# Redistribution of the last rotary-embedding sums and low-part splits between the Pool and Vector engines at the end of the QKV stage, with an early activation-table warm-up

A Trainium2 kernel in raw Bass, reviewed for correctness before it was run.

## The reference

~~~python
import numpy as np
import jax
import jax.numpy as jnp
def _softmax(x, axis=-1):
    return jax.nn.softmax(x, axis=axis)
def _gelu(x):
    return jax.nn.gelu(x, approximate=True)
def _silu(x):
    return jax.nn.silu(x)
def _sigmoid(x):
    return jax.nn.sigmoid(x)
def _layernorm(x, axis=-1, eps=1e-05):
    m = jnp.mean(x, axis=axis, keepdims=True)
    v = jnp.var(x, axis=axis, keepdims=True)
    return (x - m) / jnp.sqrt(v + eps)
def _scatter_add(tgt, idx, src, axis=0):
    return tgt.at[idx].add(src)
def _segment_sum(src, seg, n):
    return jax.ops.segment_sum(src, seg, n)
kernel_name = 'mk_prb_d2_jaxref_r8_9050da'
def setup_inputs(seed: int=0):
    np.random.seed(seed)
    _w = jnp.asarray
    def _L0_attn_setup():
        import jax, jax.numpy as jnp
        import numpy as np
        N_HEADS = 32
        N_KV_HEADS = 8
        DIM = 512
        HEAD_DIM = DIM // N_HEADS
        N_REP = N_HEADS // N_KV_HEADS
        ROPE_THETA = 10000.0
        def _apply_rope(x):
            seq = x.shape[2]
            hd = x.shape[-1]
            inv_freq = 1.0 / ROPE_THETA ** (jnp.arange(0, hd, 2, dtype=jnp.float32) / hd)
            angles = jnp.arange(seq, dtype=jnp.float32)[:, None] * inv_freq[None, :]
            cos = jnp.cos(angles)[None, None]
            sin = jnp.sin(angles)[None, None]
            x1 = x[..., 0::2]
            x2 = x[..., 1::2]
            r1 = x1 * cos - x2 * sin
            r2 = x1 * sin + x2 * cos
            return jnp.stack([r1, r2], axis=-1).reshape(x.shape)
        key = jax.random.key(seed)
        k1, k2, k3 = jax.random.split(key, 3)
        bs, seq = (1, 256)
        x = jax.random.normal(k1, (bs, seq, DIM), dtype=jnp.float32)
        w_qkv = jax.random.normal(k2, (DIM, HEAD_DIM * (N_HEADS + 2 * N_KV_HEADS)), dtype=jnp.float32) * 0.02
        w_o = jax.random.normal(k3, (N_HEADS * HEAD_DIM, DIM), dtype=jnp.float32) * 0.02
        return {'x': x, 'w_qkv': w_qkv, 'w_o': w_o}
    _L0_attn_in = _L0_attn_setup()
    def _L0_ffn_setup():
        import jax, jax.numpy as jnp
        import numpy as np
        B, S, H, I, R = (4, 32, 512, 1792, 4)
        def _anemll_linear(x, w, su, sv):
            w_eff = w * (su @ sv)
            return jnp.einsum('bsh,oh->bso', x, w_eff)
        key = jax.random.key(seed)
        ks = jax.random.split(key, 10)
        sd = 0.02
        return {'x': jax.random.normal(ks[0], (B, S, H), dtype=jnp.float32), 'gate_w': jax.random.normal(ks[1], (I, H), dtype=jnp.float32) * sd, 'gate_su': jax.random.normal(ks[2], (I, R), dtype=jnp.float32) * 0.5, 'gate_sv': jax.random.normal(ks[3], (R, H), dtype=jnp.float32) * 0.5, 'up_w': jax.random.normal(ks[4], (I, H), dtype=jnp.float32) * sd, 'up_su': jax.random.normal(ks[5], (I, R), dtype=jnp.float32) * 0.5, 'up_sv': jax.random.normal(ks[6], (R, H), dtype=jnp.float32) * 0.5, 'down_w': jax.random.normal(ks[7], (H, I), dtype=jnp.float32) * sd, 'down_su': jax.random.normal(ks[8], (H, R), dtype=jnp.float32) * 0.5, 'down_sv': jax.random.normal(ks[9], (R, I), dtype=jnp.float32) * 0.5}
    _L0_ffn_in = _L0_ffn_setup()
    def _L1_attn_setup():
        import jax, jax.numpy as jnp
        import numpy as np
        HDC_DIM = 512
        N_HEADS = 4
        HEAD_DIM = HDC_DIM // N_HEADS
        def _ste_sign(w):
            alpha = jnp.mean(jnp.abs(w), axis=-1, keepdims=True)
            hard = alpha * jnp.sign(w)
            hard = jnp.where(hard == 0, alpha, hard)
            return jax.lax.stop_gradient(hard - w) + w
        key = jax.random.key(seed)
        kx, kq, kk, kv = jax.random.split(key, 4)
        B, T = (4, 256)
        x = jax.random.normal(kx, (B, T, HDC_DIM), dtype=jnp.float32)
        bv_q = jax.random.normal(kq, (N_HEADS, HEAD_DIM), dtype=jnp.float32) * 0.02
        bv_k = jax.random.normal(kk, (N_HEADS, HEAD_DIM), dtype=jnp.float32) * 0.02
        bv_v = jax.random.normal(kv, (N_HEADS, HEAD_DIM), dtype=jnp.float32) * 0.02
        return {'x': x, 'bv_q': bv_q, 'bv_k': bv_k, 'bv_v': bv_v}
    _L1_attn_in = _L1_attn_setup()
    def _L1_ffn_setup():
        import jax, jax.numpy as jnp
        import numpy as np
        DIM = 512
        HID = 1376
        R = 16
        SCALING = 32.0 / 16.0
        def _lora_linear(x, w, a, b):
            base = jnp.einsum('bsd,od->bso', x, w)
            low = jnp.einsum('bsr,or->bso', jnp.einsum('bsd,rd->bsr', x, a), b)
            return base + low * SCALING
        key = jax.random.key(seed)
        ks = jax.random.split(key, 10)
        s_in = 1.0 / np.sqrt(DIM)
        s_hid = 1.0 / np.sqrt(HID)
        return {'x': jax.random.normal(ks[0], (4, 256, DIM), jnp.float32), 'w1': jax.random.normal(ks[1], (HID, DIM), jnp.float32) * s_in, 'w3': jax.random.normal(ks[2], (HID, DIM), jnp.float32) * s_in, 'w2': jax.random.normal(ks[3], (DIM, HID), jnp.float32) * s_hid, 'lora_A1': jax.random.normal(ks[4], (R, DIM), jnp.float32) * s_in, 'lora_B1': jax.random.normal(ks[5], (HID, R), jnp.float32) * 0.02, 'lora_A3': jax.random.normal(ks[6], (R, DIM), jnp.float32) * s_in, 'lora_B3': jax.random.normal(ks[7], (HID, R), jnp.float32) * 0.02, 'lora_A2': jax.random.normal(ks[8], (R, HID), jnp.float32) * s_hid, 'lora_B2': jax.random.normal(ks[9], (DIM, R), jnp.float32) * 0.02}
    _L1_ffn_in = _L1_ffn_setup()
    _d = {'L0_attn_x': _L0_attn_in['x'], 'L0_attn_w_qkv': _L0_attn_in['w_qkv'], 'L0_attn_w_o': _L0_attn_in['w_o'], 'L0_ffn_gate_w': _L0_ffn_in['gate_w'], 'L0_ffn_gate_su': _L0_ffn_in['gate_su'], 'L0_ffn_gate_sv': _L0_ffn_in['gate_sv'], 'L0_ffn_up_w': _L0_ffn_in['up_w'], 'L0_ffn_up_su': _L0_ffn_in['up_su'], 'L0_ffn_up_sv': _L0_ffn_in['up_sv'], 'L0_ffn_down_w': _L0_ffn_in['down_w'], 'L0_ffn_down_su': _L0_ffn_in['down_su'], 'L0_ffn_down_sv': _L0_ffn_in['down_sv'], 'L1_attn_bv_q': _L1_attn_in['bv_q'], 'L1_attn_bv_k': _L1_attn_in['bv_k'], 'L1_attn_bv_v': _L1_attn_in['bv_v'], 'L1_ffn_w1': _L1_ffn_in['w1'], 'L1_ffn_w3': _L1_ffn_in['w3'], 'L1_ffn_w2': _L1_ffn_in['w2'], 'L1_ffn_lora_A1': _L1_ffn_in['lora_A1'], 'L1_ffn_lora_B1': _L1_ffn_in['lora_B1'], 'L1_ffn_lora_A3': _L1_ffn_in['lora_A3'], 'L1_ffn_lora_B3': _L1_ffn_in['lora_B3'], 'L1_ffn_lora_A2': _L1_ffn_in['lora_A2'], 'L1_ffn_lora_B2': _L1_ffn_in['lora_B2']}
    _x0 = _d['L0_attn_x']
    _d['L0_attn_x'] = jax.random.normal(jax.random.fold_in(jax.random.key(seed), 1), (2, 512, 512), dtype=_x0.dtype)
    del _x0
    return _d
def reference(L0_attn_x, L0_attn_w_qkv, L0_attn_w_o, L0_ffn_gate_w, L0_ffn_gate_su, L0_ffn_gate_sv, L0_ffn_up_w, L0_ffn_up_su, L0_ffn_up_sv, L0_ffn_down_w, L0_ffn_down_su, L0_ffn_down_sv, L1_attn_bv_q, L1_attn_bv_k, L1_attn_bv_v, L1_ffn_w1, L1_ffn_w3, L1_ffn_w2, L1_ffn_lora_A1, L1_ffn_lora_B1, L1_ffn_lora_A3, L1_ffn_lora_B3, L1_ffn_lora_A2, L1_ffn_lora_B2):
    def _L0_attn_ref(x, w_qkv, w_o):
        import jax, jax.numpy as jnp
        import numpy as np
        N_HEADS = 32
        N_KV_HEADS = 8
        DIM = 512
        HEAD_DIM = DIM // N_HEADS
        N_REP = N_HEADS // N_KV_HEADS
        ROPE_THETA = 10000.0
        def _apply_rope(x):
            seq = x.shape[2]
            hd = x.shape[-1]
            inv_freq = 1.0 / ROPE_THETA ** (jnp.arange(0, hd, 2, dtype=jnp.float32) / hd)
            angles = jnp.arange(seq, dtype=jnp.float32)[:, None] * inv_freq[None, :]
            cos = jnp.cos(angles)[None, None]
            sin = jnp.sin(angles)[None, None]
            x1 = x[..., 0::2]
            x2 = x[..., 1::2]
            r1 = x1 * cos - x2 * sin
            r2 = x1 * sin + x2 * cos
            return jnp.stack([r1, r2], axis=-1).reshape(x.shape)
        bs, seq, _ = x.shape
        qkv = x @ w_qkv
        q_sz = N_HEADS * HEAD_DIM
        kv_sz = N_KV_HEADS * HEAD_DIM
        xq = qkv[..., :q_sz].reshape(bs, seq, N_HEADS, HEAD_DIM).transpose(0, 2, 1, 3)
        xk = qkv[..., q_sz:q_sz + kv_sz].reshape(bs, seq, N_KV_HEADS, HEAD_DIM).transpose(0, 2, 1, 3)
        xv = qkv[..., q_sz + kv_sz:].reshape(bs, seq, N_KV_HEADS, HEAD_DIM).transpose(0, 2, 1, 3)
        xq = _apply_rope(xq)
        xk = _apply_rope(xk)
        keys = jnp.repeat(xk, N_REP, axis=1)
        values = jnp.repeat(xv, N_REP, axis=1)
        scale = 1.0 / jnp.sqrt(jnp.float32(HEAD_DIM))
        scores = jnp.einsum('bhsd,bhtd->bhst', xq, keys) * scale
        causal = jnp.tril(jnp.ones((seq, seq), dtype=bool))[None, None]
        scores = jnp.where(causal, scores, -jnp.inf)
        probs = jax.nn.softmax(scores, axis=-1)
        out = jnp.einsum('bhst,bhtd->bhsd', probs, values)
        out = out.transpose(0, 2, 1, 3).reshape(bs, seq, N_HEADS * HEAD_DIM)
        return out @ w_o
    def _L0_ffn_ref(x, gate_w, gate_su, gate_sv, up_w, up_su, up_sv, down_w, down_su, down_sv):
        import jax, jax.numpy as jnp
        import numpy as np
        B, S, H, I, R = (4, 32, 512, 1792, 4)
        def _anemll_linear(x, w, su, sv):
            w_eff = w * (su @ sv)
            return jnp.einsum('bsh,oh->bso', x, w_eff)
        a = _anemll_linear(x, gate_w, gate_su, gate_sv)
        b = _anemll_linear(x, up_w, up_su, up_sv)
        d = jax.nn.silu(a) * b
        return _anemll_linear(d, down_w, down_su, down_sv)
    def _L1_attn_ref(x, bv_q, bv_k, bv_v):
        import jax, jax.numpy as jnp
        import numpy as np
        HDC_DIM = 512
        N_HEADS = 4
        HEAD_DIM = HDC_DIM // N_HEADS
        def _ste_sign(w):
            alpha = jnp.mean(jnp.abs(w), axis=-1, keepdims=True)
            hard = alpha * jnp.sign(w)
            hard = jnp.where(hard == 0, alpha, hard)
            return jax.lax.stop_gradient(hard - w) + w
        B, T, D = x.shape
        H, HD = (N_HEADS, HEAD_DIM)
        scale = HD ** (-0.5)
        q_bind = _ste_sign(bv_q)
        k_bind = _ste_sign(bv_k)
        v_bind = _ste_sign(bv_v)
        xh = x.reshape(B, T, H, HD)
        Q = xh * q_bind
        K = xh * k_bind
        V = xh * v_bind
        scores = jnp.einsum('bthd,bshd->bhts', Q, K) * scale
        causal = jnp.tril(jnp.ones((T, T), dtype=bool))
        attn = jnp.where(causal, jax.nn.sigmoid(scores * 4.0), 0.0)
        out = jnp.einsum('bhts,bshd->bthd', attn, V)
        return out.reshape(B, T, D)
    def _L1_ffn_ref(x, w1, w3, w2, lora_A1, lora_B1, lora_A3, lora_B3, lora_A2, lora_B2):
        import jax, jax.numpy as jnp
        import numpy as np
        DIM = 512
        HID = 1376
        R = 16
        SCALING = 32.0 / 16.0
        def _lora_linear(x, w, a, b):
            base = jnp.einsum('bsd,od->bso', x, w)
            low = jnp.einsum('bsr,or->bso', jnp.einsum('bsd,rd->bsr', x, a), b)
            return base + low * SCALING
        h1 = _lora_linear(x, w1, lora_A1, lora_B1)
        h3 = _lora_linear(x, w3, lora_A3, lora_B3)
        g = jax.nn.silu(h1) * h3
        return _lora_linear(g, w2, lora_A2, lora_B2)
    x = L0_attn_x
    xn = _layernorm(x, axis=-1)
    x = x + _L0_attn_ref(xn, L0_attn_w_qkv, L0_attn_w_o) + _L0_ffn_ref(xn, L0_ffn_gate_w, L0_ffn_gate_su, L0_ffn_gate_sv, L0_ffn_up_w, L0_ffn_up_su, L0_ffn_up_sv, L0_ffn_down_w, L0_ffn_down_su, L0_ffn_down_sv)
    xn = _layernorm(x, axis=-1)
    x = x + _L1_attn_ref(xn, L1_attn_bv_q, L1_attn_bv_k, L1_attn_bv_v) + _L1_ffn_ref(xn, L1_ffn_w1, L1_ffn_w3, L1_ffn_w2, L1_ffn_lora_A1, L1_ffn_lora_B1, L1_ffn_lora_A3, L1_ffn_lora_B3, L1_ffn_lora_A2, L1_ffn_lora_B2)
    return x
_drawn_inputs = setup_inputs
def setup_inputs(seed=0):
    import zlib
    import numpy as np
    out = dict(_drawn_inputs(seed))
    spreads = {}
    factors = {}
    for name, (base, spread) in spreads.items():
        noise = np.random.default_rng([zlib.crc32(name.encode()), seed]).standard_normal(out[name].shape)
        drawn = base * np.exp(spread * noise) if base else spread * noise
        out[name] = jnp.asarray(drawn.astype(out[name].dtype))
    for name, factor in factors.items():
        out[name] = (out[name] * factor).astype(out[name].dtype)
    return out
~~~

## The kernel before

This version passed the check below.

Parts that the change does not touch are left out, as marked.

~~~python
import concourse.bass as bass
from concourse import mybir
from contextlib import ExitStack
import numpy as np
F32 = mybir.dt.float32
F32R = mybir.dt.float32r
ALU = mybir.AluOpType
ACT = mybir.ActivationFunctionType
AXX = mybir.AxisListType.X
P = 128
B, S, D = 2, 512, 512
T = B * S
NT = T // P
NJ = S // P
NC = D // P
HEADS, KV, HD = 32, 8, 16
REP = HEADS // KV
FR = HD // 2
GROUPS = B * KV
STK = 3 * HD + 1
H1 = 4
EPS = 1e-5
NEG = -1.0e30
QW = (HEADS + 2 * KV) * HD
CH0, CH1 = 1792 // P, 11
STEPS = 16 * CH0
# ... lines 27 to 37 left out
class Norm:
    def __init__(self, nc, ctx, tag, src, dst, need, bank, ident, xT_hi, xT_lo, side="left"):
        sb = lambda n, s, d=F32: ctx.enter_context(nc.sbuf_tensor(f"{tag}_{n}", s, d, side=side))
        sem = lambda n: nc.alloc_semaphore(f"{tag}_{n}")
        self.src, self.dst, self.need, self.bank = src, dst, need, bank
        self.stats = sb("stats", [P, NT, 6])
        self.mv = sb("mv", [P, NT, 2])
        self.std = sb("std", [P, NT])
        self.rstd = sb("rstd", [P, NT])
        self.ident, self.xT_hi, self.xT_lo = ident, xT_hi, xT_lo
# ... lines 48 to 55 left out
    def dve_stats(self, dve, t):
        dve.wait_ge(*self.need(t))
        dve.bn_stats(self.stats[:, t, :], self.src[:, t, :]).then_inc(self.raw, 1)
        dve.wait_ge(self.raw, t + 1)
        dve.bn_aggr(self.mv[:, t, :], self.stats[:, t, :]).then_inc(self.stat, 1)
    def act_std(self, act, t):
        act.wait_ge(self.stat, t + 1)
        act.activation(self.std[:, t:t + 1], self.mv[:, t, 1:2], ACT.Sqrt, bias=EPS, scale=1.0).then_inc(self.stdd, 1)
    def dve_norm(self, dve, t):
        dve.wait_ge(self.stdd, t + 1)
        dve.reciprocal(self.rstd[:, t:t + 1], self.std[:, t:t + 1]).then_inc(self.rst, 1)
        dve.wait_ge(self.rst, t + 1)
        dve.tensor_scalar(self.dst[:, t, :], self.src[:, t, :], self.mv[:, t, 0:1], self.rstd[:, t:t + 1],
                          ALU.subtract, ALU.mult).then_inc(self.normed, 1)
    def pe_transpose(self, pe, t, bank_used_by):
        pe.wait_ge(self.normed, t + 1)
# ... lines 72 to 80 left out
    def dve_lo(self, dve, t):
        dve.wait_ge(self.hi, t + 1)
        dve.tensor_tensor(self.xT_lo[:, :, t * P:(t + 1) * P], self.bank(t)[:, :].rearrange("p (c s) -> p c s", c=NC),
                          f32(self.xT_hi[:, :, t * P:(t + 1) * P]), ALU.subtract).then_inc(self.lo, 1)
def stack_hi(act, stack, raw, cols, loaded, value, done):
    act.wait_ge(loaded, value)
    act.activation(stack[:, cols], raw[:, cols], ACT.Copy).then_inc(done, 1)
def stack_lo(dve, stack, raw, left, right, hi_done, value, done):
    dve.wait_ge(hi_done, value)
    for rows, cols in ((slice(64, 96), left), (slice(32, 64), right)):
        if cols.stop > cols.start:
            dve.tensor_tensor(stack[rows, cols], raw[rows, cols], f32(stack[rows, cols]), ALU.subtract).then_inc(done, 1)
class Up:
    def __init__(self, nc, ctx, tag, n, combine, banks, w_dram, xT_hi, xT_lo, lr, hid, early):
        sb = lambda nm, s, d=F32: ctx.enter_context(nc.sbuf_tensor(f"{tag}_{nm}", s, d))
        sem = lambda nm: nc.alloc_semaphore(f"{tag}_{nm}")
# ... lines 97 to 147 left out
    def pool_lo(self, pool, o, k):
        pool.wait_ge(self.whi, 2 * o + k + 1)
        pool.tensor_tensor(self.half(self.w_lo[:, o % 2], k), self.half(self.w_eff, k), f32(self.half(self.w_hi[:, o % 2], k)),
                           ALU.subtract).then_inc(self.wlo, 1)
    def pe_product(self, pe, o, b, k, c):
        more = o + 1 < self.n
# ... lines 154 to 195 left out
    def act_tanh(self, act, o, b):
        act.wait_ge(self.mm, 4 * o + 2 * b + 1)
        if o >= 1:
            act.wait_ge(self.u, 2 * (o - 1) + b + 1)
        act.activation(self.th[:, b, :], self.product_bank(o, b, 0)[:, :], ACT.Tanh, scale=0.5).then_inc(self.tanh, 1)
    def dve_gate(self, dve, o, b):
        dve.wait_ge(self.tanh, 2 * o + b + 1)
        if o >= 1:
            dve.wait_ge(self.h, 2 * (o - 1) + b + 1)
        dve.scalar_tensor_tensor(out=self.ut[:, b, :], in0=self.th[:, b, :], scalar=1.0,
                                 in1=self.product_bank(o, b, 0)[:, :], op0=ALU.add, op1=ALU.mult).then_inc(self.u, 1)
    def dve_hidden(self, dve, o, b):
        dve.wait_ge(self.mm, 4 * o + 2 * b + 2)
# ... lines 209 to 213 left out
class Down:
    AHEAD = 3
    def __init__(self, nc, ctx, tag, n, combine, bank, w_dram, lr, hid, ends, early, small, acc, between=0):
        sb = lambda nm, s, d=F32: ctx.enter_context(nc.sbuf_tensor(f"{tag}_{nm}", s, d))
        sem = lambda nm: nc.alloc_semaphore(f"{tag}_{nm}")
# ... lines 219 to 266 left out
    def dve_wlo(self, dve, o):
        if o in self.lo_home:
            dve.wait_ge(*self.lo_home[o])
        dve.wait_ge(self.whi, o + 1)
        dve.tensor_tensor(self.low(o), self.w_eff[:, :], f32(self.w_hi[:, o, :]), ALU.subtract).then_inc(self.wlo, 1)
    def act_hhi(self, act, b, o):
        k = self.n * b + o
# ... lines 274 to 281 left out
    def pool_hlo(self, pool, b, o):
        k = self.n * b + o
        pool.wait_ge(self.hhi, k + 1)
        pool.tensor_tensor(self.h_lo[:, k % 2, :], self.hid[:, o, b * S:(b + 1) * S], f32(self.h_hi[:, k % 2, :]),
                           ALU.subtract).then_inc(self.hlo, 1)
    def pe_chunk(self, pe, b, o):
        k = self.n * b + o
# ... lines 289 to 321 left out
def qkv_stage(nc, e, d, att):
    with ExitStack() as ctx:
        sb = lambda n, s, dt=F32: ctx.enter_context(nc.sbuf_tensor(n, s, dt))
        sem = lambda n: nc.alloc_semaphore(n)
# ... lines 326 to 334 left out
        sb("stacks_kept", [P, 10 * D])
        prod = sb("rope_products", [P, 2, 4, S])
        rot = sb("rope_sum", [P, 2, 2, S])
        cos, sin = e.cos, e.sin
        x_loaded = [sem(f"x_loaded{t}") for t in range(NJ)] + [sem("x_second_batch_loaded")] * NJ
        norm = Norm(nc, ctx, "norm0", x_sb, x_sb, lambda t: (x_loaded[t], 16), lambda t: e.bank[4 + t % NJ], e.ident,
                    e.xT_hi, e.xT_lo)
        w_loaded = [sem(f"wqkv_loaded{c}") for c in range(NC)]
        consts = sem("rope_tables_loaded")
        lr_in, lr_hi = sem("lr0_loaded"), e.lr0_hi
        lr_lo, products, stored = e.lr0_lo, e.rope_products, e.rope_stored
        w_hi_ready, w_lo_ready, w_lo_last = sem("wqkv_hi_ready"), sem("wqkv_lo_ready"), sem("wqkv_lo_last_ready")
        v_mm, v_rows, v_ones = sem("v_mm"), sem("v_rows_copied"), sem("v_ones")
        v_row = w_raw[:, :, :].rearrange("p c n -> p (c n)")[:, 4 * S:6 * S].rearrange("p (b s) -> p b s", b=B)
        pair_mm, summed, hi_ready, lo_ready = sem("pair_mm"), sem("rope_summed"), sem("rope_hi_ready"), sem("rope_lo_ready")
        up = att.up
        IDENTITY_PRODUCTS = (2, 3, 2, 7)
        pairs = [(0, 0), (0, 1), (0, 2), (1, 1), (1, 2), (1, 0)]
        rows = [KV * FR, P, P]
        cols = [None, ((P, 2 * P), (3 * P, 4 * P)), ((2 * P, 3 * P), (4 * P, 5 * P))]
        def half_of(n, part):
            bank = 2 * (n % 2)
            return e.bank[bank][KV * FR * part:KV * FR * (part + 1), :] if pairs[n][1] == 0 else e.bank[bank + part][:, :]
        def sync(sp):
            sp.dma_start(e.ident[:, :], d["ident"]).then_inc(e.ident_in, 16)
            for t in range(NJ):
                sp.dma_start(x_sb[:, t, :], d["x"][t * P:(t + 1) * P, :]).then_inc(x_loaded[t], 16)
            for c in range(NC):
                sp.dma_start(w_raw[:, c, :], d["w_qkv"][c * P:(c + 1) * P, :]).then_inc(w_loaded[c], 16)
            sp.dma_start(x_sb[:, NJ:, :], d["x"][S:].rearrange("(t p) n -> p t n", p=P)).then_inc(x_loaded[NJ], 16)
            sp.dma_start(cos[:, :], d["cos"]).then_inc(consts, 16)
            sp.dma_start(sin[:, :], d["sin"]).then_inc(consts, 16)
            sp.dma_start(lr_raw[:, :], d["lr0"]).then_inc(lr_in, 16)
            sp.dma_start(e.mask[:, :], d["mask"]).then_inc(e.mask_in, 16)
            for o in range(2):
                sp.dma_start(e.up0_raw[0][:, o], d["w_gate_up0"][o]).then_inc(e.up0_raw[1][o], 16)
            def store_pair(n):
                b, k = pairs[n]
                sp.wait_ge(lo_ready, n + 1)
                dst = [e.k_hi, e.k_lo] if k == 0 else [e.q_hi, e.q_lo]
                h0, nh = (0, KV) if k == 0 else (16 * (k - 1), 16)
                for part, src in enumerate((rot_hi, rot_lo)):
                    for r in range(2):
                        sp.dma_start(dst[part][b, r, :, h0:h0 + nh, :].rearrange("f h s -> h f s"),
                                     f32(src[n][0:rows[k], r, :])).then_inc(stored[n % 2], 16)
            for n in range(3):
                store_pair(n)
            sp.wait_ge(stored[0], 128)
            sp.wait_ge(stored[1], 64)
            att.load_stack(sp, 0)
            store_pair(3)
            att.load_stack(sp, 1)
            store_pair(4)
            att.load_stack(sp, 2)
            store_pair(5)
        def gpsimd(pool):
            for b in range(B):
                pool.memset(e.v[:, b], 1.0).then_inc(v_ones, 1)
            pool.wait_ge(w_hi_ready, 1)
            pool.tensor_tensor(w_lo[:, :, 0:P], w_raw[:, :, 0:P], f32(w_hi[:, :, 0:P]), ALU.subtract).then_inc(w_lo_ready, 1)
            for c in range(NC - 1):
                pool.wait_ge(w_hi_ready, c + 2)
                pool.tensor_tensor(w_lo[:, c, P:], w_raw[:, c, P:], f32(w_hi[:, c, P:]), ALU.subtract).then_inc(w_lo_ready, 1)
            def rest(n):
                R = rows[pairs[n][1]]
                pool.wait_ge(hi_ready, n + 1)
                if n == 2:
                    pool.wait_ge(stored[0], 64)
                if n == 5:
                    pool.wait_ge(lo_ready, 5)
                pool.tensor_tensor(rot_lo[n][0:R], rot[0:R, n % 2], f32(rot_hi[n][0:R]), ALU.subtract).then_inc(lo_ready, 1)
            for n, (b, k) in enumerate(pairs):
                pool.wait_ge(products, 4 * (n + 1))
                if n >= 2:
                    pool.wait_ge(lo_ready, n - 1)
                R = rows[k]
                pool.tensor_tensor(rot[0:R, n % 2, 0, :], prod[0:R, n % 2, 0, :], prod[0:R, n % 2, 1, :],
                                   ALU.subtract).then_inc(summed, 1)
                pool.tensor_tensor(rot[0:R, n % 2, 1, :], prod[0:R, n % 2, 2, :], prod[0:R, n % 2, 3, :],
                                   ALU.add).then_inc(summed, 1)
                if 1 <= n <= 3:
                    rest(n - 1)
                if n == 2:
                    pool.wait_ge(lo_ready, 2)
                    att.key_ones(pool)
                if n == 3:
                    for k in range(2):
                        up.pool_lo(pool, 0, k)
            rest(5)
        def scalar(act):
            def split_keys():
                for c in range(NC):
                    act.wait_ge(w_loaded[c], 16)
                act.activation(w_hi[:, :, 0:P], w_raw[:, :, 0:P], ACT.Copy).then_inc(w_hi_ready, 1)
            norm.act_std(act, 0)
            norm.act_std(act, 1)
            norm.act_std(act, 2)
            norm.act_hi(act, 0)
            norm.act_std(act, 3)
            norm.act_hi(act, 1)
            norm.act_hi(act, 2)
            split_keys()
            norm.act_hi(act, 3)
            for c in range(NC):
                act.activation(w_hi[:, c, P:], w_raw[:, c, P:], ACT.Copy).then_inc(w_hi_ready, 1)
            for t in range(NJ, NT):
                norm.act_std(act, t)
            act.wait_ge(v_ones, B)
            def copy_rows(b):
                act.wait_ge(v_mm, b + 1)
                act.activation(v_row[:, b, :], e.bank[6 + b][:, :], ACT.Copy).then_inc(v_rows, 1)
            def place_values(b):
                act.wait_ge(norm.transposed, NT + b + 1)
                act.activation(e.v[:, b, :, :, 0:HD],
                               e.bank[6 + b][:, :].rearrange("p (j g x) -> p j g x", j=NJ, g=KV), ACT.Copy).then_inc(e.v_out, 1)
            for t in range(NJ, NT):
                norm.act_hi(act, t)
            for n, (b, k) in enumerate(pairs):
                if n == 1:
                    stack_hi(act, e.lr0, lr_raw, slice(0, LR0_FIRST), lr_in, 16, lr_hi)
                if n == 2:
                    copy_rows(0)
                if n == 3:
                    place_values(0)
                    for factor in range(2):
                        up.act_hi(act, 0, factor)
                if n == 4:
                    copy_rows(1)
                act.wait_ge(summed, 2 * (n + 1))
                if 2 <= n <= 4:
                    act.wait_ge(stored[n % 2], 64 * (n // 2))
                act.activation(rot_hi[n][0:rows[k]], rot[0:rows[k], n % 2], ACT.Copy).then_inc(hi_ready, 1)
                if n == 4:
                    place_values(1)
        def vector(dve):
            norm.dve_stats(dve, 0)
            for t in range(1, NJ):
                norm.dve_stats(dve, t)
                norm.dve_norm(dve, t - 1)
            norm.dve_norm(dve, NJ - 1)
            for t in range(NJ):
                norm.dve_lo(dve, t)
            for t in range(NJ, NT):
                norm.dve_stats(dve, t)
            dve.wait_ge(w_hi_ready, NC + 1)
            dve.tensor_tensor(w_lo[:, NC - 1, P:], w_raw[:, NC - 1, P:], f32(w_hi[:, NC - 1, P:]), ALU.subtract).then_inc(w_lo_last, 1)
            for t in range(NJ, NT):
                norm.dve_norm(dve, t)
            dve.wait_ge(consts, 32)
            def rest(n):
                R = rows[pairs[n][1]]
                dve.wait_ge(hi_ready, n + 1)
                dve.wait_ge(lo_ready, n)
                dve.tensor_tensor(rot_lo[n][0:R], rot[0:R, n % 2], f32(rot_hi[n][0:R]), ALU.subtract).then_inc(lo_ready, 1)
            for n, (b, k) in enumerate(pairs):
                dve.wait_ge(pair_mm, n + 1)
                if n >= 2:
                    dve.wait_ge(summed, 2 * (n - 1))
                R = rows[k]
                scale = 1.0 if k == 0 else HD ** -0.5
                for m, (src, table) in enumerate(((0, cos), (1, sin), (0, sin), (1, cos))):
                    dve.scalar_tensor_tensor(out=prod[0:R, n % 2, m, :], in0=half_of(n, src),
                                             scalar=scale, in1=table[0:R, :], op0=ALU.mult,
                                             op1=ALU.mult).then_inc(products, 1)
                if n == 1:
                    for t in range(NJ, NT):
                        norm.dve_lo(dve, t)
                if n == 2:
                    stack_lo(dve, e.lr0, lr_raw, slice(0, D), slice(D, LR0_FIRST), lr_hi, 1, lr_lo)
                if n == 3:
                    for k in range(2):
                        up.dve_combine(dve, 0, k)
                if n == 4:
                    rest(3)
            rest(4)
        def tensor(pe):
            pe.wait_ge(e.ident_in, 16)
            def pair(n):
                b, k = pairs[n]
                if n >= 2:
                    pe.wait_ge(products, 4 * (n - 1))
                for r in range(1 if k == 0 else 2):
                    own = slice(0, P) if k == 0 else slice(*cols[k][r])
                    for c in range(NC):
                        if (n, r) == (1, 0) and c < NC - 1:
                            pe.wait_ge(w_lo_ready, c + 2)
                        if (n, r) == (1, 0) and c == NC - 1:
                            pe.wait_ge(w_lo_last, 1)
                        last = three_pass(pe, e.bank[2 * (n % 2) + r][:, :], w_hi[:, c, own], w_lo[:, c, own],
                                          e.xT_hi[:, c, b * S:(b + 1) * S], e.xT_lo[:, c, b * S:(b + 1) * S],
                                          c == 0, c == NC - 1)
                last.then_inc(pair_mm, 1)
            def value_rows(b):
                own = slice(5 * P, 6 * P)
                for c in range(NC):
                    last = three_pass(pe, e.bank[6 + b][:, :], w_hi[:, c, own], w_lo[:, c, own],
                                      e.xT_hi[:, c, b * S:(b + 1) * S], e.xT_lo[:, c, b * S:(b + 1) * S], c == 0, c == NC - 1)
                last.then_inc(v_mm, 1)
            def turn_values(b):
                pe.wait_ge(v_rows, b + 1)
                for j in range(NJ):
                    last = pe.transpose(e.bank[6 + b][:, j * P:(j + 1) * P], v_row[:, b, j * P:(j + 1) * P], e.ident[:, :])
                last.then_inc(norm.transposed, 1)
            def identity_products(count):
                for _ in range(count):
                    pe.matmul(e.bank[0][:, 0:P], e.ident[:, :], e.ident[:, :], start=True, stop=True)
            identity_products(14)
            for t in range(NJ):
                norm.pe_transpose(pe, t, -1)
                identity_products(IDENTITY_PRODUCTS[t])
            pe.wait_ge(norm.lo, NJ)
            pe.wait_ge(w_lo_ready, 1)
            pair(0)
            pair(1)
            for t in range(NJ, NT):
                norm.pe_transpose(pe, t, t - NJ)
            pair(2)
            pe.wait_ge(norm.lo, NT)
            value_rows(0)
            pair(3)
            turn_values(0)
            pe.wait_ge(lr_lo, 2)
            for factor in range(2):
                up.pe_factor(pe, 0, factor)
            pair(4)
            value_rows(1)
            pair(5)
            turn_values(1)
        return Stage(sync, gpsimd, scalar, vector, tensor)
class Ring:
    def __init__(self, banks, first):
        self.banks, self.order, self.done, self.first = banks, {}, [], first
    def place(self, unit, sem, value):
        self.order[unit] = len(self.done)
        self.done.append((sem, value))
    def bank(self, unit):
        return self.banks[self.order[unit] % len(self.banks)]
    def free(self, pe, unit):
        n = self.order[unit] - len(self.banks)
        pe.wait_ge(*(self.done[n] if n >= 0 else self.first[n]))
class UpInRing(Up):
# ... lines 576 to 599 left out
LEAD, EVERY = 4, 3
MAX_PIECES = [(3, h, 1) for h in range(4)] + [(2, h, 1) for h in range(4)] + [(1, 0, 2), (1, 2, 2), (0, 0, 4)]
MAX_END = [1, 2, 3, 4, 5, 6, 7, 8, 10, 12, 16]
MAX_BURST = [(0, 2), (2, 5), (5, 8), (8, 11)]
KEY_PIECES = [(j, i) for i in (3, 2, 1, 0) for j in range(i + 1)]
KEY_BURST = [(0, 2), (2, 5), (5, 8), (8, 10)]
KEYS = len(KEY_PIECES)
BLOCK_OF = {(j, i): sum(NJ - m for m in range(j)) + i - j for j, i in KEY_PIECES}
HIGH_AT, LOW_AT = 3, 1
BURSTS = 4 * (GROUPS + 1)
# ... lines 610 to 621 left out
DOWN_FACTOR = {211: 0, 214: 1, 217: 2}
DOWN_COMBINE, DOWN_HI, DOWN_LO = {212: 0, 215: 1, 218: 2}, {213: 0, 216: 1, 219: 2}, {213: 0, 216: 1, 219: 2}
HIDDEN_HI, HIDDEN_LO = {214: 0, 217: 1}, {215: 0, 218: 1}
def attention_stage(nc, e, d):
    with ExitStack() as ctx:
        sb = lambda n, s, dt=F32: ctx.enter_context(nc.sbuf_tensor(n, s, dt))
        sem = lambda n: nc.alloc_semaphore(n)
# ... lines 629 to 647 left out
        LOADS = 16 * 6
# ... lines 649 to 676 left out
        def load_stack(sp, g):
# ... lines 678 to 687 left out
            qs = lambda x: x[:, REP * kv:REP * (kv + 1), :]
            for part, (q, k) in enumerate(((qh, kh), (qh, kl), (ql, kh))):
                at = slice(r + part * HD, r + (part + 1) * HD)
                sp.dma_start(f32(qst[at, slot, :, :]), qs(q)).then_inc(stk[g % 4], 16)
# ... lines 692 to 704 left out
        def sync(sp):
# ... lines 706 to 708 left out
            for step in range(STEPS):
                if factor_before(step - 1) and factor_before(step - 1)[1] == 1:
# ... lines 711 to 715 left out
                    if o == 4:
                        sp.wait_ge(e.lr0_lo, 2 + len(LR0_REST))
                        sp.dma_start(lrd_raw, d["lrd0"]).then_inc(e.lrd0_in, 16)
                    if o >= CH0 - 1:
# ... lines 720 to 800 left out
        def vector(dve):
            def maxima(g, p):
# ... lines 803 to 807 left out
                for n in range(nh):
                    own = wide.bank(("maxima", g, p))[:, n * w:(n + 1) * w]
                    dve.tensor_tensor_reduce(out=own, in0=own,
                                             in1=e.mask[:, S - w:S], scale=1.0, scalar=NEG, op0=ALU.add, op1=ALU.max,
                                             accum_out=rmax[:, i, h + n:h + n + 1]).then_inc(reduced, 1)
            def negate(g, half):
# ... lines 814 to 847 left out
        def tensor(pe):
            def max_scores(g, p):
# ... lines 850 to 852 left out
                K = slice(r, r + STK - 1)
# ... lines 854 to 868 left out
            def key_scores(g, p):
# ... lines 870 to 876 left out
                K = slice(r, r + STK)
# ... lines 878 to 891 left out
            for step in range(STEPS):
                if step == 16:
                    pe.wait_ge(e.lr0_lo, 2 + len(LR0_REST))
                if step == min(DOWN_FACTOR):
                    pe.wait_ge(lrd_lo, len(LRD0_PARTS))
                if step in DOWN_FACTOR:
                    e.down0.pe_factor(pe, DOWN_FACTOR[step])
# ... lines 899 to 924 left out
def down0_stage(nc, e, d, attention, small):
    with ExitStack() as ctx:
        sb = lambda n, s, dt=F32: ctx.enter_context(nc.sbuf_tensor(n, s, dt))
        sem = lambda n: nc.alloc_semaphore(n)
# ... lines 929 to 949 left out
        UNITS = [(b, c) for b in range(B) for c in range(NC)]
# ... lines 951 to 956 left out
        BIND_STEPS = 8
        norm = e.norm1
        def sync(sp):
# ... lines 960 to 968 left out
            for o in range(4, CH0):
                down.sp_load(sp, o)
                if o == 5:
# ... lines 972 to 978 left out
                    sp.dma_start(sel_raw[:, :, :], d["head_rows"]).then_inc(sel_in, 16)
                if 6 <= o < 6 + len(UNITS):
                    load_att(o - 6)
            for c in range(NC):
# ... lines 983 to 985 left out
            sp.dma_start(e.lr1_right[:, :], d["lr1"][:, D:LR1_FIRST]).then_inc(e.lr1_in, 16)
            sp.wait_ge(bc_mm, len(UNITS))
            sp.dma_start(e.den[0:96, 0:D], d["lr1"][:, 0:D]).then_inc(e.lr1_in, 16)
            sp.wait_ge(wo_lo_s, 2)
# ... lines 990 to 997 left out
        def gpsimd(pool):
            def att_low(n):
                b, c = UNITS[n]
                pool.wait_ge(a_hi_s, n + 1)
                pool.tensor_tensor(a_lo[:, n % 2, :], att[:, b, c, :], f32(a_hi[:, n % 2, :]), ALU.subtract).then_inc(a_lo_s, 1)
            for o in range(2, CH0):
                down.pool_hlo(pool, 0, o)
# ... lines 1005 to 1057 left out
        def vector(dve):
# ... lines 1059 to 1064 left out
            for o in range(down.AHEAD, CH0):
# ... lines 1066 to 1071 left out
                if o == 8:
                    dve.wait_ge(rden_hi, 1)
                    for b in range(B):
                        low = slice((2 * b + 1) * HEADS, (2 * b + 2) * HEADS)
                        dve.tensor_tensor(rden[low, :], den[low, :], f32(rden[low, :]), ALU.subtract).then_inc(rden_s, 1)
                down.dve_wlo(dve, o)
                if o >= CH0 - 3:
                    normalise(o - CH0 + 3)
            normalise(NC - 1)
            for c in range(NC):
                dve.wait_ge(wo_hi_s, c + 1)
                dve.tensor_tensor(wo_lo[:, c, :], down.w_raw[:, (CH0 + c) % 4, :], f32(wo_hi[:, c, :]),
                                  ALU.subtract).then_inc(wo_lo_s, 1)
                normalise(NC + c)
            steps = [0]
# ... lines 1087 to 1091 left out
            step(dve.tensor_scalar(sign[:, :], bv[:, :], 0.0, 2.0, ALU.is_ge, ALU.mult))
            step(dve.tensor_scalar(sign[:, :], sign[:, :], -1.0, None, ALU.add))
            step(dve.tensor_tensor(bind[:, :], bv[:, :], sign[:, :], ALU.mult))
            step(dve.reduce_sum(alpha[:, :], bind[:, :], axis=AXX))
            step(dve.tensor_scalar(bind[:, :], sign[:, :], alpha[:, 0:1], None, ALU.mult))
            step(dve.tensor_scalar(bind[:, :], bind[:, :], 1.0 / P, None, ALU.mult))
            step(dve.tensor_tensor(bind[:, :], bind[:, :], bv[:, :], ALU.subtract))
            step(dve.tensor_tensor(bind[:, :], bind[:, :], bv[:, :], ALU.add))
            dve.wait_ge(b_t, 1)
            step(dve.tensor_copy(cols[:, :], e.bank[6][:, 0:2 * 32]))
            step(dve.tensor_tensor(e.qk[:, :], cols[:, 0:H1], cols[:, 32:32 + H1], ALU.mult))
            def total(t):
                dve.wait_ge(down.full, t + 1)
                dve.tensor_tensor(res[:, t, :], res[:, t, :], down.acc(t)[:, :], ALU.add).then_inc(e.sum0, 1)
            dve.wait_ge(res_in, 16)
            for t in range(NJ):
# ... lines 1108 to 1114 left out
        def tensor(pe):
# ... lines 1116 to 1123 left out
            for b in range(B):
# ... lines 1125 to 1130 left out
                for c in range(NC):
                    if b == 0 and c >= 1 and NC + c + 1 < len(UNITS):
                        broadcast(NC + c + 1)
                    n = NC * b + c
# ... lines 1135 to 1145 left out
                if b == 0:
                    pe.wait_ge(att_n, len(UNITS))
                    pe.wait_ge(bstep, BIND_STEPS)
                    pe.transpose(e.bank[6][:, 0:64], bind[0:64, :], e.ident[0:64, 0:64]).then_inc(b_t, 1)
# ... lines 1150 to 1153 left out
U_STEPS = 22
SCORES_AT = [0, 4, 8, 12]
TANH_AT, MASK_AT, HI_AT, LO_AT = 1, 2, 3, 4
VALUES1_AT = [6, 10, 14, 18]
ROWS_AT, TURN_AT = 19, 21
# ... lines 1159 to 1164 left out
def layer1_stage(nc, e, d, outer):
    with ExitStack() as ctx:
        sb = lambda n, s, dt=F32: ctx.enter_context(nc.sbuf_tensor(n, s, dt))
        sem = lambda n: nc.alloc_semaphore(n)
        norm, units = e.norm1, [(b, h) for b in range(B) for h in range(H1)]
        NL = D + 2 * CH1 * P
        FIRST = LR1_FIRST
        TRANSPOSE_AT, SPLIT_AT = {1: NJ, 2: NJ + 1, 3: NJ + 2, 5: NJ + 3}, {2: NJ, 3: NJ + 1, 4: NJ + 2, 6: NJ + 3}
        with ExitStack() as before_hidden:
            lr_raw = before_hidden.enter_context(nc.sbuf_tensor("lr1_raw", [96, NL], F32))
        e.hid1 = outer.enter_context(nc.sbuf_tensor("hidden1", [P, CH1, T], F32))
        lr1 = sb("lr1", [96, NL], F32R)
        up = Up(nc, ctx, "up1", CH1, (ALU.mult, 2.0, ALU.add), e.bank[0:3] + e.bank[7:8], d["w_gate_up1"], e.xT_hi, e.xT_lo, lr1, e.hid1,
                e.up1_raw)
        lr_in, lr_hi, lr_lo = sem("lr1_loaded"), sem("lr1_hi"), sem("lr1_lo")
# ... lines 1180 to 1199 left out
        def dve_key(dve, n):
# ... lines 1201 to 1203 left out
            if n >= 1:
                dve.wait_ge(k_lo_s, n)
            dve.tensor_tensor(xk[:, :], f32(e.xT_hi[:, h, tok]), f32(e.xT_lo[:, h, tok]), ALU.add).then_inc(x_sum, 1)
            dve.wait_ge(x_sum, n + 1)
            dve.tensor_scalar(xk[:, :], xk[:, :], e.qk[:, h:h + 1], None, ALU.mult).then_inc(k_s, 1)
# ... lines 1209 to 1213 left out
        def dve_key_lo(dve, n):
            dve.wait_ge(k_hi_s, n + 1)
            dve.tensor_tensor(xk_lo[:, n % 2, :], xk[:, :], f32(xk_hi[:, n % 2, :]), ALU.subtract).then_inc(k_lo_s, 1)
        def pool_value(pool, n):
            b, h = units[n]
# ... lines 1219 to 1229 left out
        def dve_value_lo(dve, n):
            dve.wait_ge(v_hi_s, n + 1)
            dve.scalar_tensor_tensor(out=v_lo[:, n % 2], in0=vt[:, :, :], scalar=0.5, in1=f32(v_hi[:, n % 2]),
                                     op0=ALU.mult, op1=ALU.subtract).then_inc(v_lo_s, 1)
        def pe_scores(pe, n, j):
            b, h = units[n]
# ... lines 1236 to 1243 left out
        def act_tanh(act, n, j):
            m = NJ * n + j
            act.wait_ge(sc_mm, m + 1)
            if m >= 2:
                act.wait_ge(a_lo_s, m - 1)
            act.activation(th[:, m % 2, 0:width(j)], e.bank[3 + m % 2][:, 0:width(j)], ACT.Tanh,
                           scale=2.0 * P ** -0.5).then_inc(th_s, 1)
        def pool_mask(pool, n, j):
# ... lines 1252 to 1262 left out
        def dve_weight_lo(dve, n, j):
            m = NJ * n + j
            dve.wait_ge(a_hi_s, m + 1)
            dve.scalar_tensor_tensor(out=a_lo[:, m % 2, 0:width(j)], in0=th[:, m % 2, 0:width(j)], scalar=1.0,
                                     in1=f32(a_hi[:, m % 2, 0:width(j)]), op0=ALU.add, op1=ALU.subtract).then_inc(a_lo_s, 1)
        def pe_values(pe, n, j):
            m = NJ * n + j
# ... lines 1270 to 1286 left out
        def dve_add(dve, n):
            b, h = units[n]
            dve.wait_ge(turned, n + 1)
            own = e.acc[:, b * NJ:(b + 1) * NJ, h * P:(h + 1) * P]
            dve.tensor_tensor(own, own, e.bank[6][:, :].rearrange("p (i s) -> p i s", i=NJ), ALU.add).then_inc(acc_s, 1)
        def sync(sp):
            sp.dma_start(lr_raw[:, FIRST:], d["lr1"][:, FIRST:]).then_inc(lr_in, 16)
# ... lines 1294 to 1300 left out
        def gpsimd(pool):
# ... lines 1302 to 1304 left out
            for o in range(CH1):
                for r in range(16):
# ... lines 1307 to 1310 left out
                    for j in range(NJ):
                        if s == SCORES_AT[j] + MASK_AT:
                            pool_mask(pool, n, j)
                    if s == 16 and n + 1 < len(units):
                        pool_value(pool, n + 1)
        def scalar(act):
# ... lines 1317 to 1327 left out
            for o in range(CH1):
                for r in range(16):
# ... lines 1330 to 1343 left out
                    if s == ROWS_AT:
                        act_rows(act, n)
                    if s == 17 and n + 1 < len(units):
                        act_key(act, n + 1)
                    if s == 19 and n + 1 < len(units):
                        act_value(act, n + 1)
                    if step in DOWN1_HI:
# ... lines 1351 to 1353 left out
        def vector(dve):
            dve.wait_ge(lr_hi, 1)
            dve.tensor_tensor(lr1[64:96, 0:D], e.den[64:96, 0:D], f32(lr1[64:96, 0:D]), ALU.subtract).then_inc(lr_lo, 1)
            dve.wait_ge(lr_hi, 2)
            dve.tensor_tensor(lr1[32:64, D:FIRST], e.lr1_right[32:64, :], f32(lr1[32:64, D:FIRST]),
                              ALU.subtract).then_inc(lr_lo, 1)
            norm.dve_lo(dve, 0)
            norm.dve_lo(dve, 1)
# ... lines 1362 to 1373 left out
            for o in range(CH1):
                for r in range(16):
# ... lines 1376 to 1388 left out
                    for j in range(NJ):
                        if s == SCORES_AT[j] + LO_AT:
                            dve_weight_lo(dve, n, j)
                    if n + 1 < len(units):
                        if s == 15:
                            dve_key(dve, n + 1)
# ... lines 1395 to 1403 left out
        def tensor(pe):
# ... lines 1405 to 1408 left out
            for o in range(CH1):
                for r in range(16):
# ... lines 1411 to 1419 left out
                    if 16 * o + r == min(DOWN1_FACTOR):
                        pe.wait_ge(lr_lo, 3 + len(LRD1_PARTS))
                    if 16 * o + r in DOWN1_FACTOR:
                        e.down1.pe_factor(pe, DOWN1_FACTOR[16 * o + r])
# ... lines 1424 to 1440 left out
        stage.before_down = dict(
            hidden=up.h, factor_free={0: (up.u, 2 * CH1 - 3), 1: (up.h, 2 * CH1 - 3), 2: (up.u, 2 * CH1 - 1), 3: (acc_s, len(units))},
            hi_home={0: (up.wlo, 2 * CH1), 3: (up.mm, 4 * CH1)}, lo_home={8: (pv_mm, NJ * len(units))},
            bank_free={0: (th_s, NJ * len(units) - 1), 1: (th_s, NJ * len(units)), 2: (up.h, 2 * CH1 - 1), 3: (rows_s, len(units)),
                       4: (up.u, 2 * CH1), 5: (up.h, 2 * CH1)},
            added=(acc_s, len(units)))
        return stage
def down1_stage(nc, e, d, out, layer1):
    with ExitStack() as ctx:
        sem = lambda n: nc.alloc_semaphore(n)
        before = layer1.before_down
        down = e.down1 = Down1(nc, ctx, "down1", CH1, (ALU.mult, 2.0, ALU.add), e.bank, d["w_down1"], e.lrd1, e.hid1, True,
                               e.down1_raw, None, (3, 4, 1, 5, 2, 7, 0, 6), 36352 // 4)
        down.factor_free, down.hidden = before["factor_free"], before["hidden"]
# ... lines 1455 to 1476 left out
        def vector(dve):
# ... lines 1478 to 1481 left out
            for t in range(NT):
                dve.wait_ge(down.full, t + 1)
                dve.tensor_tensor(e.acc[:, t, :], e.acc[:, t, :], down.acc(t)[:, :], ALU.add).then_inc(out_s, 1)
        def tensor(pe):
            for b in range(B):
# ... lines 1487 to 1489 left out
def build(nc, d, out):
    e = Env()
    with ExitStack() as ctx:
        def holder(stack, side):
            return lambda n, s, dt=F32: stack.enter_context(nc.sbuf_tensor(n, s, dt, side=side))
        sb = holder(ctx, "left")
        sem = lambda n: nc.alloc_semaphore(n)
        dram = lambda n, s: nc.dram_tensor(n, s, F32, kind="Internal").ap()
        e.bank = [ctx.enter_context(nc.psum_tensor(f"bank{n}", [P, 512], F32)) for n in range(8)]
# ... lines 1499 to 1613 left out
def _rope_tables():
    inv = (np.float32(1.0) / np.float32(10000.0) ** (np.arange(0, HD, 2, dtype=np.float32) / np.float32(HD))).astype(np.float32)
    angle = (np.arange(S, dtype=np.float32)[:, None] * inv[None, :]).astype(np.float32)
    rep = lambda a: np.ascontiguousarray(np.tile(a.astype(np.float32).T, (P // FR, 1)))
# ... lines 1618 to 1622 left out
def kernel(**inputs):
# ... lines 1624 to 1631 left out
    bind = np.zeros((96, P), np.float32)
    for n, name in enumerate(("q", "k", "v")):
        bind[32 * n:32 * n + H1] = i[f"L1_attn_bv_{name}"]
    cos, sin = _rope_tables()
# ... lines 1636 to 1663 left out
    d = {n: nc.dram_tensor(f"in_{n}", a.shape, mybir.dt.from_np(a.dtype), kind="ExternalInput").ap() for n, a in arrays.items()}
    out = nc.dram_tensor("out", (T, D), F32, kind="ExternalOutput").ap()
# ... lines 1666 to 1669 left out
~~~

## The change

The tail of the QKV stage is rebalanced. The Vector engine, which has just formed the four rotary products of the last key pair, now also does that pair's two sums, and Pool takes over the low-part split of pair 4 before that of pair 5. The Scalar engine runs a one-column Tanh into a spent normalisation column while it would otherwise wait, so that the table the next stage needs is already loaded.

~~~diff
--- before.py
+++ after.py
@@ -399,12 +399,12 @@
                 R = rows[pairs[n][1]]
                 pool.wait_ge(hi_ready, n + 1)
                 if n == 2:
                     pool.wait_ge(stored[0], 64)
-                if n == 5:
-                    pool.wait_ge(lo_ready, 5)
+                if n == 4:
+                    pool.wait_ge(lo_ready, 4)
                 pool.tensor_tensor(rot_lo[n][0:R], rot[0:R, n % 2], f32(rot_hi[n][0:R]), ALU.subtract).then_inc(lo_ready, 1)
-            for n, (b, k) in enumerate(pairs):
+            for n, (b, k) in enumerate(pairs[:-1]):
                 pool.wait_ge(products, 4 * (n + 1))
                 if n >= 2:
                     pool.wait_ge(lo_ready, n - 1)
                 R = rows[k]
@@ -419,8 +419,9 @@
                     att.key_ones(pool)
                 if n == 3:
                     for k in range(2):
                         up.pool_lo(pool, 0, k)
+            rest(4)
             rest(5)
         def scalar(act):
             def split_keys():
                 for c in range(NC):
@@ -465,8 +466,9 @@
                     act.wait_ge(stored[n % 2], 64 * (n // 2))
                 act.activation(rot_hi[n][0:rows[k]], rot[0:rows[k], n % 2], ACT.Copy).then_inc(hi_ready, 1)
                 if n == 4:
                     place_values(1)
+                    act.activation(norm.std[:, 0:1], norm.mv[:, 0, 1:2], ACT.Tanh)
         def vector(dve):
             norm.dve_stats(dve, 0)
             for t in range(1, NJ):
                 norm.dve_stats(dve, t)
@@ -505,9 +507,14 @@
                     for k in range(2):
                         up.dve_combine(dve, 0, k)
                 if n == 4:
                     rest(3)
-            rest(4)
+            dve.wait_ge(lo_ready, len(pairs) - 2)
+            dve.wait_ge(summed, 2 * len(pairs) - 2)
+            for m, op in enumerate((ALU.subtract, ALU.add)):
+                dve.wait_ge(products, 4 * len(pairs) - 2 + 2 * m)
+                dve.tensor_tensor(rot[0:rows[0], 1, m, :], prod[0:rows[0], 1, 2 * m, :], prod[0:rows[0], 1, 2 * m + 1, :],
+                                  op).then_inc(summed, 1)
         def tensor(pe):
             pe.wait_ge(e.ident_in, 16)
             def pair(n):
                 b, k = pairs[n]
~~~

## The check

The check is the build for the chip, then a run in the instruction-level simulator with its race detector on. The run must end, and the outputs must be finite and agree with the reference within bounds. The ways it can end:

A. it passes
B. a data race: two accesses to the same memory (SBUF, PSUM or DRAM) that nothing orders, a PSUM bank conflict among them
C. a semaphore race: a wait that different increments can meet, or an increment or clear that is not ordered with a wait and can change what the wait sees
D. deadlock or hang: instructions wait on each other for ever, whether the build finds the cycle, the simulator stops, or the run times out
E. NaN or inf turns up in an output or on the way
F. wrong values: finite, but they differ from the reference by more than the check allows
G. a read of memory that was never written or still holds another tile's data, or an access out of bounds
H. the build refuses the kernel: no space, an operand or instruction that the hardware rules do not allow, or a check of the builder such as low-precision accumulation
I. the chip stops the program with an error

## The review, before the run

**`summed`.** Pool now loops over `pairs[:-1]` and gives 5 × 2 = 10 increments. Vector gives 11 and 12 after `dve.wait_ge(summed, 2 * len(pairs) - 2)`, which is 10, so the two incrementers are ordered. Scalar waits for `2 * (n + 1)`: 10 at n = 4 can only be Pool's, and 12 at n = 5 needs both Vector sums. The product loop's waits reach at most 8. Safe.

**`lo_ready`.** Pool gives 1, 2 and 3. Vector's `rest(3)` waits for 3 and gives 4. Pool's `rest(4)` waits for 4 and gives 5, and `rest(5)` follows on the same queue and gives 6. `store_pair(n)` waits for n + 1, so stores 4 and 5 see the right splits. Dropping the old wait for 5 is right, since one engine now makes both increments.

**`products`.** Pair 5 makes increments 21 to 24. The new waits are 22 for m = 0 (products 0 and 1) and 24 for m = 1 (products 2 and 3). These same-engine waits are needed: the Trainium skill's VectorE page says the drain between Vector operations does not make a same-engine read-after-write safe.

**`rot` slot 1.** Its earlier users are pair 3's sums, Scalar's high part and Vector's `rest(3)`. They are closed by `summed` ≥ 10, by `hi_ready` ≥ 4 inside `rest(3)`, and by `lo_ready` ≥ 4. After the write, Scalar waits for `summed` 12, and Pool's `rest(5)` waits for `hi_ready` 6, so Pool's read is ordered through Scalar.

**`rot` slot 0 and `rot_lo[4]`.** Pool wrote the slot. `rest(4)` waits for `hi_ready` 5, and Scalar reached that only after `stored[0]` ≥ 128. So the stores of pairs 0 and 2 are done before a shared low buffer is written again.

**`prod`.** Slot 1 is refilled for n = 5 after `summed` ≥ 8, when pair 3's sums are done. Slot 0's last Pool reads are covered by `summed` ≥ 10.

**Deadlock.** Pool's `rest(4)` needs Scalar's n = 4 and Vector's `rest(3)`. Neither needs anything from Pool beyond its n = 4 sums. Scalar's `place_values(1)` needs PE's `pair(5)` and `turn_values(1)`, which need `products` ≥ 16 and `v_rows` 2. Vector's final sums need nothing later from Pool. No cycle.

**Shapes and numerics.** Pair 5 is `(1, 0)`, so `rows[0]` = 64 and slot 5 % 2 = 1. Subtract then add matches the old Pool code, in fp32. Both SBUF inputs start at partition 0.

**The dummy Tanh.** It reads `norm.mv[:, 0, 1:2]`, written long before and already read by `act_std`. It overwrites `norm.std[:, 0:1]`, whose only reader is the reciprocal of t = 0. That read is ordered ahead through `normed`, the PE transpose and Scalar's own high split. The input is a finite variance, and the result is unused.

**Least trust: memory that the next stage reuses.** `norm0` lives in the QKV stage's ExitStack, so attention tensors may overlay `std`. Those already written here are the stacks (held by `stacks_kept`) and the `up` weights from n = 3. An `up` tensor over `std` could not start inside `prod` or `rot`, which are live then. It would have to begin in the first bytes of the 320-byte norm block, which is unlikely.

For later writers, Pool has waited for `hi_ready` 6, Sync for `lo_ready` 6, and `dve_gate` waits for a later Scalar instruction. An early Vector write with no Scalar wait could conflict. Vector also no longer waits for `hi_ready` 5, so the same question applies to an early Vector write over `rot` slot 0. The attention layout is not shown, so this stays open. The exposed writes look small and few.

Chances: A 78%, B 12%, C 2%, D 2%, E 1%, F 3%, G 1%, H 1%, I 0%.

Forecast: A

## The result

The version passed the check. It also gave the right result on a Trainium2 chip.

## An earlier try

An earlier version of this change failed with a semaphore race:

~~~text
SemaphoreRace: DVE (I-1756) increments semaphore 176:rope_summed from 10 to 11 and is not ordered after Activation (I-724)'s wait for it >= 10, which can be met by Pool (I-397) (incremented it to 9), Pool (I-398) (incremented it to 10) and also by Pool (I-397) (incremented it to 9) and this update: on hardware the wait may pass after either.
~~~

From that version to this one:

~~~diff
--- before.py
+++ after.py
@@ -396,19 +396,18 @@
                 pool.wait_ge(w_hi_ready, c + 2)
                 pool.tensor_tensor(w_lo[:, c, P:], w_raw[:, c, P:], f32(w_hi[:, c, P:]), ALU.subtract).then_inc(w_lo_ready, 1)
             def rest(n):
                 R = rows[pairs[n][1]]
                 pool.wait_ge(hi_ready, n + 1)
                 if n == 2:
                     pool.wait_ge(stored[0], 64)
                 if n == 4:
                     pool.wait_ge(lo_ready, 4)
-                    pool.wait_ge(stored[0], 128)
                 pool.tensor_tensor(rot_lo[n][0:R], rot[0:R, n % 2], f32(rot_hi[n][0:R]), ALU.subtract).then_inc(lo_ready, 1)
             for n, (b, k) in enumerate(pairs[:-1]):
                 pool.wait_ge(products, 4 * (n + 1))
                 if n >= 2:
                     pool.wait_ge(lo_ready, n - 1)
                 R = rows[k]
                 pool.tensor_tensor(rot[0:R, n % 2, 0, :], prod[0:R, n % 2, 0, :], prod[0:R, n % 2, 1, :],
                                    ALU.subtract).then_inc(summed, 1)
                 pool.tensor_tensor(rot[0:R, n % 2, 1, :], prod[0:R, n % 2, 2, :], prod[0:R, n % 2, 3, :],
@@ -504,18 +503,19 @@
                         norm.dve_lo(dve, t)
                 if n == 2:
                     stack_lo(dve, e.lr0, lr_raw, slice(0, D), slice(D, LR0_FIRST), lr_hi, 1, lr_lo)
                 if n == 3:
                     for k in range(2):
                         up.dve_combine(dve, 0, k)
                 if n == 4:
                     rest(3)
             dve.wait_ge(lo_ready, len(pairs) - 2)
+            dve.wait_ge(summed, 2 * len(pairs) - 2)
             for m, op in enumerate((ALU.subtract, ALU.add)):
                 dve.wait_ge(products, 4 * len(pairs) - 2 + 2 * m)
                 dve.tensor_tensor(rot[0:rows[0], 1, m, :], prod[0:rows[0], 1, 2 * m, :], prod[0:rows[0], 1, 2 * m + 1, :],
                                   op).then_inc(summed, 1)
         def tensor(pe):
             pe.wait_ge(e.ident_in, 16)
             def pair(n):
                 b, k = pairs[n]
                 if n >= 2:
~~~

## Which parts matter

Each of these was run through the same check:

- the change without its part at lines 403 to 406 (from `if n == 5:`) of the kernel before: failed with a data race ("RaceCondition: Single-core race (core 0) / WRITE(rope_sum) without proper synchronization with prior op WRITE(rope_sum) which is DVE instruction #71, but this WRITE is only synchronized with DVE instructions through #70. / Prior Instruction I-1760 : DVE TensorTensor wait:S[rope_prod_ready]>=22 out=[dt.float32@rope_sum_set+1024:[[2048, 64], [1, 512]]] in=[dt.float32@rope_products_set+2048:[[4096, 64], [1, 512]], dt.float32@rope_products_set+2560:[[4096, 64], [1, 512]]] op=AluOpType.subtract  update:S[rope_summed]++1")
- the change without its part at lines 423 to 423 (from `rest(5)`) of the kernel before: deadlocked ("DeadlockException: Deadlock detected! / simulate(): machine quiescent with 27 timeline(s) still parked — deadlock: /   core 0 I-115: parked on SemWait { wait: SyncWait { sync_type: semaphore, id: 178, ant_name: Some("rope_lo_ready"), wait_mode: sem_ge_imm, wait_value: Some(6), wait_reg: None }, receive_overhead_ns: 0 }")
- the change without its part at lines 509 to 509 (from `rest(4)`) of the kernel before: failed with a data race ("RaceCondition: Single-core race (core 0) / WRITE(rope_lo) without proper synchronization with prior op WRITE(rope_lo) which is Pool instruction #31, but this WRITE is only synchronized with Pool instructions through #30. / Prior Instruction I-401 :  PL TensorTensor wait:S[rope_lo_ready]>=4 out=[dt.float32r@rope_lo_set:[[2048, 128], [1, 1024]]] in=[dt.float32@rope_sum_set:[[2048, 128], [1, 1024]], dt.float32@rope_hi_set:[[2048, 128], [1, 1024]]] op=AluOpType.subtract  update:S[rope_lo_ready]++1")

## Why

**Two engines raising one semaphore.** `rope_summed` now takes increments 1 to 10 from Pool, which loops over `pairs[:-1]`. It takes 11 and 12 from Vector. The line that keeps them apart is `dve.wait_ge(summed, 2 * len(pairs) - 2)`, a wait for 10.

The earlier try lacked that line and failed with a semaphore race. Vector's other gates do not reach Pool's tenth increment. The loop waits for `summed` 8 at n = 5, `lo_ready` 4 is met by Vector's own `rest(3)`, and `products` 22 is Vector's own count. So Pool's ninth increment plus one of Vector's could make 10 while Pool's add for pair 4 was still running. Scalar's `act.wait_ge(summed, 2 * (n + 1))` at n = 4 would then let it read `rot` slot 0 half done.

In that failing run the value did go "from 10 to 11", so the simulated order was the intended one. The detector objected to the missing ordering. The added wait closed no cycle in the passing run. The waits directly in front of Pool's sums for pair 4 are `products` 20 and `lo_ready` 3, both given before Vector's tail; the `whi` waits in `up.pool_lo`, earlier on Pool's queue, are raised on lines that are left out.

**Who owns pair 5's sums.** Pool must give them up when Vector takes them. With the old loop and the old `if n == 5` wait left in Pool, the run failed with two unordered writes of `rope_sum`. One of the two was Vector's subtract, waiting for `rope_prod_ready` 22.

**Who owns the split of pair 4.** Vector's `rest(4)` had to go when Pool gained one. With Vector's old tail kept, both engines wrote `rope_lo` behind equal gates, `hi_ready` 5 and `lo_ready` 4, and the detector reported the race.

**The count of `rope_lo_ready`.** The last call in this stage's `sync` is `store_pair(5)`, which waits with `sp.wait_ge(lo_ready, n + 1)`, that is 6. Pool's tail gives increments 5 and 6. Without Pool's `rest(4)` the increments are three from Pool's loop, one from Vector's `rest(3)` and one from `rest(5)`. The sum stops at 5 and nothing is left to give the sixth. The run deadlocked with a wait for `rope_lo_ready` 6 parked.

**The dropped store wait.** The earlier try had `pool.wait_ge(stored[0], 128)` in `rest(4)`. It is redundant: Scalar's `act.wait_ge(stored[n % 2], 64 * (n // 2))` asks for 128 at n = 4 before it gives `hi_ready` 5, and `rest(4)` waits for `hi_ready` 5. The passing run agrees.

**`rot` slot 1.** Vector overwrites it after `lo_ready` 4. That covers its own read in `rest(3)` and, through the `hi_ready` 4 wait inside it, Scalar's read.

**Reads of Vector's own products.** The waits for 22 and 24 order each sum after the two products it reads. The Trainium skill's VectorE page says that the drain between operations does not make a same-engine read-after-write safe. No run shown leaves these waits out.

**What stays open.** No run shown removes the Tanh. It writes `norm.std[:, 0:1]`, whose reader, the reciprocal for t = 0, finished long before. Whether a next-stage tensor lies over that column cannot be read from the printed lines; the passing run reported no conflict. No timing is shown, so the gain from the warm-up and the rebalancing is unknown.

## On a chip

The result states that this version also gave the right result on a Trainium2 chip, so the values are not left open for that run. Nothing shown measures speed there, or how the earlier try would have behaved on the chip; the detector's text says only that on hardware its wait "may pass after either".

## The review in hindsight

The forecast was right. The step that decided it was the first one: "Vector gives 11 and 12 after `dve.wait_ge(summed, 2 * len(pairs) - 2)`, which is 10, so the two incrementers are ordered." That is the very line whose absence made the earlier try fail, and the review tied it to Scalar's wait for 10.

The paragraph on `rot_lo[4]` also held. It found the store ordering through Scalar's `stored[0]` wait for 128, which is why the extra Pool wait of the earlier try could go. The count of `lo_ready` to 6 matches the deadlock seen when Pool's `rest(4)` is left out.

The doubt it kept, a next-stage tensor laid over `std` or `rot`, rested on lines that are left out. It was stated as open, and a data race of any kind was given 12%. The passing run found no such conflict.

## What to carry to other kernels

When work moves from one engine to another, check every semaphore that now has two incrementing engines: at each hand-over, see that the engine taking over waits until the other has given all the increments meant to come before, or a wait in between can be met by the wrong mix. Intended order in one simulated run does not excuse the missing wait. Check also that the old owner's copy of the work is gone and that the total still reaches the largest value waited for: a duplicate here was a data race, and a missing increment was a deadlock. Before dropping a wait as redundant, check that a wait which stays cannot be met until the same semaphore has reached at least the same value, as `hi_ready` 5 could not be here before `stored[0]` 128.
